# A change to a kernel

A Trainium2 kernel in raw Bass. Each change is traced through the code before it is run; then its result is given, and at the end why.

## The inputs

From the reference program:

~~~python
kernel_name = 'mk_perceiver_d1_seqx_r4_5b818a'
~~~

The reference program's inputs, by name, type and shape:

~~~text
x: float32 [2, 256, 256]
ctx_1024: float32 [2, 4096, 256]
L0_xattn_w_q: float32 [256, 1024]
L0_xattn_w_k: float32 [256, 1024]
L0_xattn_w_v: float32 [256, 1024]
L0_xattn_w_o: float32 [1024, 256]
L0_attn_wq: float32 [256, 256]
L0_attn_wk: float32 [256, 256]
L0_attn_wv: float32 [256, 256]
L0_attn_wo: float32 [256, 256]
L0_ffn_Wg: float32 [256, 8]
L0_ffn_bg: float32 [8]
L0_ffn_W1: float32 [8, 256, 256]
L0_ffn_b1: float32 [8, 256]
L0_ffn_W2: float32 [8, 256, 256]
L0_ffn_b2: float32 [8, 256]
~~~

## The kernel

This version passes the check below. Parts that the changes do not touch are left out, as marked.

~~~python
import math
from contextlib import ExitStack
import concourse.bass as bass
from concourse import mybir
FP32 = mybir.dt.float32
FP16 = mybir.dt.float16
BF16 = mybir.dt.bfloat16
ALU = mybir.AluOpType
ACT = mybir.ActivationFunctionType
AX = mybir.AxisListType
P = 128
B, TQ, TK, D = 2, 256, 4096, 256
T = B * TQ
NT = T // P
NC = D // P
# ... lines 16 to 18 left out
ORDER = tuple((hp, b) for b in range(B) for hp in range(3)) + tuple((i // 2, i % 2) for i in range(6, STEPS - 6)) + tuple(
    (hp, b) for b in range(B) for hp in range(HP - 3, HP))
DONE0 = STEPS - 3
FIRST1 = 3
SLOTS = TK // P
KCH = TK // 512
CS = 512 // P
# ... lines 26 to 31 stand in the diff
ES = 256.0
IQ = 11
DV = 7
# ... lines 35 to 37 left out
SCORE_BANKS = ((0, 1), (3, 4))
ACC = 2
FREE = 3
PK = 4
PV = 5
MX = 6
SIDE = 7
PERIODS = SLOTS // 4
PAIRS_A_STEP = SLOTS // 2
EARLY = 0
# ... lines 48 to 55 stand in the diff
OT_IN, Y_IN, SPLIT_V_IN, SPLIT_K_IN, Q_IN = 1, 2, 3, 4, 6
TURN_IN = {3: 0, 4: 1, 5: 2, 6: 3}
VARIANCE_IN, ROOT_IN, NORMALISED_IN, XT_IN = 3, 4, 5, 7
# ... lines 59 to 71 left out
XN_BANKS, GATE_BANKS, BEST_BANKS, SUM_BANKS = (2, 4), (3, 5), (3, 7), (0, 6)
# ... lines 73 to 76 left out
AVERAGE_AFTER = {4: (0, None), 6: (1, 0), 8: (2, 1), 9: (3, 2), 11: (None, 3)}
# ... lines 78 to 82 left out
UNIT_BANKS = ((6, 3), (0, 2))
NU = 2 * KCH
NP = 8
NX = 4
# ... lines 87 to 90 left out
def perceiver(nc, x, ctx, wq, wk, wv, wo, aq, ak, av, ao, gw, gb, w1, b1, w2, b2, out):
# ... lines 92 to 94 left out
    def sem(name):
        return stack.enter_context(nc.semaphore(name))
    with stack:
        ps = stack.enter_context(nc.psum_tensor("ps", [P, 8, 512], FP32))
        ctx_hi = sb("ctx_hi", [P, B, KCH, NC, 512], FP16)
        ctx_lo = sb("ctx_lo", [P, B, KCH, NC, 512], FP16)
# ... lines 101 to 117 left out
        xnT = sb("xnT", [P, NC, T])
# ... lines 119 to 138 left out
        raw1 = [m[:, 1, :, :, :].rearrange("p u c k -> p (u c k)").bitcast(FP32)
                .rearrange("p (u t d) -> p u t d", u=KCH, d=D) for m in (ctx_hi, ctx_lo)]
        p_raw = probs[:, 0:NX, :, :]
        p_hi = probs[:, NX:NP, :, :].rearrange("p n h q -> p (n h q)").bitcast(FP16) \
            .rearrange("p (n h q) -> p n h q", n=NP, h=2)
        p_lo = psums[:, :, :, :, :].rearrange("p b k h q -> p (b k h q)").bitcast(FP16) \
            .rearrange("p (n h q) -> p n h q", n=NP, h=2)
        copies = psums[:, :, :, :, :].rearrange("p b k h q -> p b k (h q)")
        nat = spare[:, :].bitcast(FP16).rearrange("p (n i w) -> p n i w", n=NAT, i=2)
        hi32 = ctx_hi[:, :, :, :, :].rearrange("p b u c k -> p (b u c k)").bitcast(FP32)
        lo32 = ctx_lo[:, :, :, :, :].rearrange("p b u c k -> p (b u c k)").bitcast(FP32)
        w1_p, w2_p = (m.bitcast(FP16).rearrange("p (i e c n) -> p i e c n", i=2, e=E, c=NC)
# ... lines 151 to 157 stand in the diff
        v32 = v_sb[:, :, :, :, :].rearrange("p n s h d -> p (n s h d)").bitcast(FP32)
        rqk = wqk_raw[:, :, :, :, :].rearrange("p b i c n -> p (b i c n)").bitcast(BF16) \
            .rearrange("p (i g t) -> p i g t", i=2, g=4)
        rq, rk = rqk[:, 0, :, :], rqk[:, 1, :, :]
        square = lo32[:, 1024:2048].rearrange("p (n t) -> p n t", n=4)
# ... lines 163 to 167 left out
        ratio = [k32[:, 0:2048].rearrange("p (k w) -> p k w", k=2),
                 k32[:, 2048:4096].rearrange("p (k w) -> p k w", k=2),
                 halves[:, 0, :, :],
                 lo32[:, 4096:6144].rearrange("p (k w) -> p k w", k=2),
                 v32[:, 0:2048].rearrange("p (k w) -> p k w", k=2),
                 halves[:, 1, :, :],
                 lo32[:, 6144:8192].rearrange("p (k w) -> p k w", k=2),
# ... lines 175 to 177 left out
        o_T = lo32[:, 1536:2048].rearrange("p (n q) -> p n q", n=2)
# ... lines 179 to 215 left out
        s_xc = sem("s_xc")
        s_tn = sem("s_tn")
        s_hc = sem("s_hc")
        s_lc = sem("s_lc")
# ... lines 220 to 271 left out
        s_tc = sem("s_tc")
        s_vec = sem("s_vec")
# ... lines 274 to 279 stand in the diff
        s_sq = sem("s_sq")
        s_nm = sem("s_nm")
# ... lines 282 to 310 left out
        def at_least(eng, semaphore, count):
            if not (isinstance(count, int) and count <= 0):
                eng.wait_ge(semaphore, count)
# ... lines 314 to 331 left out
        def split_context_high(act, i, halves=(0, 1)):
            b, u = divmod(i, KCH)
            if b == 0:
                act.wait_ge(s_ctx[u], 16)
            else:
                act.wait_ge(s_raw[u], 32)
            if i >= NAT + BY_PE:
                act.wait_ge(s_dh[i % NAT], 16)
            parts = raw_parts(i)
            for raw, tiles in [parts[h] for h in halves if h < len(parts)]:
                last = nc.scalar.activation(nat_part(i, 0, tiles), raw, ACT.Copy)
            if 1 in halves:
                last.then_inc(s_th, 1)
            else:
                last.then_inc(s_t2, 1)
        def split_context_low(eng, ops, i, halves=(0, 1)):
            if 1 in halves:
                eng.wait_ge(s_th, i - BY_PE + 1)
# ... lines 350 to 368 left out
        def row_bank(i, b):
            return ROW_BANKS[i % len(ROW_BANKS)] if b else PV
# ... lines 371 to 392 left out
        def tail_constants(pool):
# ... lines 394 to 399 left out
            for base, step, mult in ((0, -32, 1), (15, 32, -1)):
                done += 1
                pool.wait_ge(s_tc, done)
                nc.gpsimd.affine_select(out=head_rows[:, :], in_=head_rows[:, :],
                                        compare_op=ALU.is_ge, fill=0.0, base=base,
                                        pattern=[[step, 4]], channel_multiplier=mult) \
                    .then_inc(s_tc, 1)
            pool.wait_ge(s_tc, done + 1)
            for i, r in enumerate((16, 17)):
# ... lines 409 to 415 left out
            for e in range(E):
                i = nc.gpsimd.memset(rank[:, :, e], float(E - e))
# ... lines 418 to 426 stand in the diff
            for w, part in enumerate(parts):
                rows = slice(64 * w, 64 * w + 64)
                pool.wait_ge(s_tc, TC + 1 + 2 * product + w)
                nc.gpsimd.tensor_copy(
                    place[rows, part, :, :].rearrange("p g (j n) -> p g j n", j=4)
# ... lines 432 to 434 left out
        def tail_pool(pool):
            pool.wait_ge(s_pv, STEPS * SLOTS)
            for t in range(NT):
                nc.gpsimd.memset(vx[:, t, :, SD:SD + 1], 1.0)
                i = nc.gpsimd.memset(vx[:, t, :, SD + 1:32], 0.0)
# ... lines 440 to 444 left out
            for i in range(B * LAST):
                pool.wait_ge(s_hh, i + 1)
                nc.gpsimd.tensor_tensor(hid_p[:, i % 4, 1, :], hid_m[:, i % 4, :],
                                        hid_p[:, i % 4, 0, :], ALU.subtract).then_inc(s_hl, 1)
        def turn_weights(pe, w):
            if w == 0:
                pe.wait_ge(s_aw, 4 * 16)
# ... lines 452 to 457 stand in the diff
                                      a_raw[:, w, t, c * P:(c + 1) * P], ident[:, :])
            mm.then_inc(s_at, 1)
        def take_turned(act, w):
            act.wait_ge(s_at, w + 1)
            if w < 2:
# ... lines 463 to 474 stand in the diff
            pe.wait_ge(s_ln, (2 + b) * LN)
            for c in range(NC):
                for t in range(2):
                    mm = pe.transpose(ps[:, PV, (2 * c + t) * P:(2 * c + t + 1) * P],
                                      xn[:, 2 * b + t, c * P:(c + 1) * P], ident[:, :])
# ... lines 480 to 485 stand in the diff
        def qk(pe, i, b):
            w, g = divmod(i, 4)
# ... lines 488 to 506 stand in the diff
            pe.wait_ge(s_sq, 8 * b + i + 1)
            pe.matmul(ps[:, row_bank(i, b), 0:TQ], sel[:, w, :], square_of(i, b),
# ... lines 509 to 544 left out
        def distances(pe, m, b, g, kt, jj):
# ... lines 546 to 557 left out
            for i, (k_part, q_part) in enumerate(((0, 0), (0, 1), (1, 0))):
                for j in (2 * jj, 2 * jj + 1):
                    rows, bank = slice(32 * j, 32 * j + 32), UNIT_BANKS[b][jj] + j % 2
                    pe.matmul(ps[:, bank, 0:TQ], qkx[rows, 1, k_part, g, keys],
                              qkx[rows, 0, q_part, g, queries], start=(i == 0), stop=(i == 2))
            for j in (2 * jj, 2 * jj + 1):
                rows, bank = slice(32 * j, 32 * j + 32), UNIT_BANKS[b][jj] + j % 2
# ... lines 565 to 567 left out
        def tail_pe(pe, turn_last, last_output):
# ... lines 569 to 577 left out
            def project_output(b):
                pe.wait_ge(s_xc, NC + B + 2 * b + 1)
# ... lines 580 to 588 left out
            def logits(b):
                pe.wait_ge(s_xc, NC + B + 2 * b + 2)
# ... lines 591 to 597 left out
            def values(b):
                pe.wait_ge(s_xc, NC + b + 1)
# ... lines 600 to 604 left out
            pe.wait_ge(s_ac, 4)
# ... lines 606 to 638 left out
            for u, (m, gg, b, g, kt, jj) in enumerate(attn_units()[16:]):
                distances(pe, m, b, g, kt, jj)
                summed, turned = AVERAGE_AFTER.get(u, (None, None))
# ... lines 642 to 745 left out
        def split_experts_high(act, k):
# ... lines 747 to 752 left out
            nc.scalar.activation(high, raw, ACT.Copy, scale=ES).then_inc(s_eh, 1)
# ... lines 754 to 758 left out
        def squares(act, i, b):
# ... lines 760 to 762 left out
            nc.scalar.activation(square_of(i, b), ps[:, row_bank(i, b), 0:TQ], ACT.Square,
                                 scale=(1.0, 0.5)[i // 4]) \
# ... lines 765 to 776 left out
        def take_placed(act, b, g):
# ... lines 778 to 780 left out
            nc.scalar.activation(rq[:, g, :], ps[:, PLACE_BANKS[b][g % 2][0], 0:TQ],
                                 ACT.Copy).then_inc(s_pq, 1)
        def tail_act(act, take_turned_output):
            def take_values(b):
                act.wait_ge(s_vp, 2 * b + 2)
                for t in (2 * b, 2 * b + 1):
                    nc.scalar.activation(vx[:, t, :, 0:SD],
                                         ps[:, t, 0:D].rearrange("p (h d) -> p h d", d=SD),
                                         ACT.Copy).then_inc(s_vx, 1)
# ... lines 790 to 810 left out
            def weights(gg):
                act.wait_ge(s_lg, gg + 1)
                nc.scalar.activation(ratio[gg], ratio[gg], ACT.Exp, scale=-2.0).then_inc(s_wt, 1)
# ... lines 814 to 827 left out
            def take_average(gg):
# ... lines 829 to 831 left out
                nc.scalar.activation(o_T[:, gg % 2, :], ps[:, 4 + gg % 2, 0:TQ], ACT.Copy).then_inc(s_oe, 1)
            def take_turned(n, b, bank):
                act.wait_ge(s_xt, NC + B + n)
                nc.scalar.activation(xnT[:, :, b * TQ:(b + 1) * TQ],
                                     ps[:, bank, :].rearrange("p (c t) -> p c t", c=NC), ACT.Copy) \
                    .then_inc(s_xc, 1)
# ... lines 838 to 878 left out
            for k in range(B * LAST + 1):
# ... lines 880 to 888 left out
                if k >= 1:
# ... lines 890 to 892 left out
                    nc.scalar.activation(hid_p[:, (k - 1) % 4, 0, :], hid_m[:, (k - 1) % 4, :],
                                         ACT.Copy).then_inc(s_hh, 1)
# ... lines 895 to 900 left out
        def row_vectors(dve):
# ... lines 902 to 917 left out
            sign, value, first, temp = (rvec[:, i:i + 1] for i in range(6, 10))
            nc.vector.tensor_tensor(first, r0, r1, ALU.add)
            link(nc.vector.tensor_tensor(temp, r2, r3, ALU.add))
            nc.vector.tensor_scalar(value, rk_, 1e6, rq_, ALU.mult, ALU.add).then_inc(s_vec, 1)
# ... lines 922 to 929 left out
        def low_rows(dve, i, b):
# ... lines 931 to 933 left out
            nc.vector.scalar_tensor_tensor(
                qkx[:, w, 1, g, tokens], ps[:, row_bank(i, b), 0:TQ], vecs[:, 1 - w:2 - w],
                qkx[:, w, 0, g, tokens], ALU.add, ALU.subtract).then_inc(s_lx, 1)
# ... lines 937 to 965 left out
        def ratios(dve, m, gg, b, kt, jj):
# ... lines 967 to 978 left out
            part = head_part(gg, kt, slice(2 * jj, 2 * jj + 2)).rearrange("p (h q) -> p h q", h=2)
            nc.vector.tensor_scalar(part, pair[:, :, 0:TQ], 0.0, None, ALU.max).then_inc(s_rt, 1)
            dve.wait_ge(s_rt, 2 * m + 1)
            nc.vector.scalar_tensor_tensor(part, pair[:, :, TQ:2 * TQ], 1e6, part,
                                           ALU.min, ALU.mult).then_inc(s_rt, 1)
        def tail_dve(dve, variance, normalised):
# ... lines 985 to 990 left out
            def take_turned(n, b, bank):
                dve.wait_ge(s_xt, NC + B + n)
                nc.vector.tensor_copy(xnT[:, :, b * TQ:(b + 1) * TQ],
                                      ps[:, bank, :].rearrange("p (c t) -> p c t", c=NC)).then_inc(s_xc, 1)
            def take_normalised(b):
                dve.wait_ge(s_xt, NC + B + 2 * b + 2)
                turned = ps[:, XN_BANKS[b], :].rearrange("p (c t) -> p c t", c=NC)
                cols = slice(b * TQ, (b + 1) * TQ)
                nc.vector.tensor_copy(xnT_p[:, 0, :, cols], turned).then_inc(s_xh, 1)
                take_turned(2 * b + 2, b, XN_BANKS[b])
                dve.wait_ge(s_xh, b + 1)
                nc.vector.tensor_tensor(xnT_p[:, 1, :, cols], turned, xnT_p[:, 0, :, cols],
# ... lines 1003 to 1008 stand in the diff
                inverses(dve, 1, k)
            for g in range(4):
# ... lines 1011 to 1016 left out
            def normalise(b):
                dve.wait_ge(s_ot, 4 * (b + 1))
                o = ps[:, 6:8, :].rearrange("p t (h d) -> p t h d", h=SH)
                for t in range(2):
                    i = nc.vector.reciprocal(orec[:, b, t, :], o[:, t, :, SD])
                i.then_inc(s_dv, 1)
                dve.wait_ge(s_dv, DV + b + 1)
                for t in range(2):
                    i = nc.vector.tensor_tensor(
                        xn[:, 2 * b + t, :].rearrange("p (h d) -> p h d", h=SH), o[:, t, :, 0:SD],
                        orec[:, b, t, :].unsqueeze(2).to_broadcast([P, SH, SD]), ALU.mult)
                i.then_inc(s_on2, 1)
            for u, (m, gg, b, g, kt, jj) in enumerate(attn_units()[16:]):
# ... lines 1030 to 1069 left out
            def masked(k):
# ... lines 1071 to 1075 left out
                nc.vector.tensor_tensor(hid_m[:, k % 4, :], hid[:, k % 4, :],
                                        ps[:, MASK_BANKS[k // NC % E], 0:TQ],
                                        ALU.mult).then_inc(s_hm, 1)
            def add_experts(b):
                dve.wait_ge(s_yo, LAST * (b + 1))
                nc.vector.scalar_tensor_tensor(
                    x_sb[:, 2 * b:2 * b + 2, :].rearrange("p t c -> p (t c)"), ps[:, SUM_BANKS[b], :],
                    1.0 / ES, x_sb[:, 2 * b:2 * b + 2, :].rearrange("p t c -> p (t c)"),
                    ALU.mult, ALU.add).then_inc(s_x1, 1)
# ... lines 1085 to 1107 left out
        def _(sp):
# ... lines 1109 to 1127 left out
            def load_context(u):
                for i in range(2):
                    to = last_raw[:, 2 * i:2 * i + 2, :] if u == KCH - 1 else raw1[i][:, u + 1, :, :]
                    first = 4 * (u % 2) + 2 * i
                    sp.dma_start(to, chunks[1, u // 2, :, first:first + 2, :]).then_inc(s_raw[u], 16)
            def turn_context(i, low):
                b, u = divmod(i, KCH)
                def low_done(i):
                    if i < KCH + EARLY:
                        sp.wait_ge(s_tl, i - BY_PE + 1)
# ... lines 1138 to 1141 left out
                else:
                    sp.wait_ge(s_th, i - BY_PE + 1)
# ... lines 1144 to 1157 left out
            def step(n):
# ... lines 1159 to 1168 left out
                if n == DONE0:
                    sp.wait_ge(s_v, DONE0 * KCH)
# ... lines 1171 to 1189 left out
        def _(pe):
# ... lines 1191 to 1197 left out
            def project_q(n, par, b):
                at_least(pe, s_vl, (n - 2) * KCH + Q_IN + 1)
                pe.wait_ge(s_wqk[par], load_count(n, par, 32))
                for c in range(NC):
                    mm = pe.matmul(ps[:, q_bank(n), 0:TQ], wqk_raw[:, par, 0, c, :],
                                   xnT[:, c, b * TQ:(b + 1) * TQ],
                                   start=(c == 0), stop=(c == NC - 1))
                mm.then_inc(s_q, 1)
            def project_k(j, n, par, b, bank):
                if j == 0:
                    pe.wait_ge(s_wkl, n + 1)
                if n == FIRST1:
                    pe.wait_ge(s_dh[j], 32 if j >= BY_PE else 16)
                    pe.wait_ge(s_dl[j], 32 if j >= BY_PE else 16)
                keys = slice(512 * j, 512 * (j + 1))
                for c in range(NC):
                    for i, (w, y) in enumerate(((wk_hi, ctx_hi), (wk_hi, ctx_lo), (wk_lo, ctx_hi))):
                        mm = pe.matmul(ps[:, bank, :], w[:, par, c, :], y[:, b, j, c, :],
                                       start=(c == 0 and i == 0), stop=(c == 1 and i == 2))
                mm.then_inc(s_k, 1)
# ... lines 1218 to 1227 stand in the diff
                                          first_context(j)[0][:, t, c * P:(c + 1) * P], ident[:, :])
                mm.then_inc(s_tn, 1)
            def project_first_k(j, part):
                bank = (PV, PK)[j % 2]
                if part == 0:
                    at_least(pe, s_kl, j - 1)
                    if j == 0:
                        pe.wait_ge(s_wkl, 1)
                    if j < BY_PE:
                        pe.wait_ge(s_hc, j + 1)
                    else:
                        pe.wait_ge(s_dh[j], 16)
                    for w in (wk_hi, wk_lo):
                        for c in range(NC):
                            pe.matmul(ps[:, bank, :], w[:, 0, c, :], ctx_hi[:, 0, j, c, :],
                                      start=(w is wk_hi and c == 0), stop=False)
                    return
                if j < BY_PE:
                    pe.wait_ge(s_lc, j + 1)
                else:
                    pe.wait_ge(s_dl[j], 16)
                for c in range(NC):
                    mm = pe.matmul(ps[:, bank, :], wk_hi[:, 0, c, :], ctx_lo[:, 0, j, c, :],
# ... lines 1251 to 1256 left out
            def project_v(j, n, par, b, bank, halves=(0, 1)):
                if j == 0 and 0 in halves:
                    pe.wait_ge(s_wvl, n + 1)
                for t in [2 * half + i for half in halves for i in range(2)]:
                    toks = slice(t * P, (t + 1) * P)
                    k = 0
                    for c in range(NC):
                        for y, w in ((ctx_hi, wv_hi), (ctx_hi, wv_lo), (ctx_lo, wv_hi)):
                            mm = pe.matmul(ps[:, bank, t * P:(t + 1) * P], y[:, b, j, c, toks],
# ... lines 1266 to 1269 left out
            def maxima(u, n, par):
                j, t = divmod(u, 2)
                pe.wait_ge(s_kh, n * KCH + j + 1)
                if u == 0:
                    pe.wait_ge(s_qh, n + 1)
                if n:
                    pe.wait_ge(s_red, n * NU + u)
                else:
                    at_least(pe, s_red, u - 1)
                if (n, u) == (0, 0):
                    pe.wait_ge(s_ql, 1)
                if n and t == 0:
# ... lines 1282 to 1287 stand in the diff
                    pe.wait_ge(s_ya, STEPS - 2)
                bank = MX if n or t == 0 else SCORE_BANKS[0][0]
                for h in range(2):
                    rows = slice(64 * h, 64 * h + 64)
                    mm = pe.matmul(ps[:, bank + 1 - h, :], q_hi[rows, n % 3, t * P:(t + 1) * P],
                                   k_p[rows, par, 0, 512 * j:512 * (j + 1)], start=True, stop=True)
                mm.then_inc(s_mx, 1)
            def max_rows(n):
                pe.wait_ge(s_mn, n + 1)
                for t in range(2):
                    mm = pe.transpose(ps[:, SIDE, t * P:(t + 1) * P], m_neg[:, t, :], ident[:, :])
# ... lines 1299 to 1329 left out
            def scores(n, pair, par):
                for k in range(2):
                    s = 2 * pair + k
                    keys, cols = slice(s * P, (s + 1) * P), slice(k * TQ, (k + 1) * TQ)
                    for i, (k_part, q_part) in enumerate(((0, q_hi), (0, q_lo), (1, q_hi))):
# ... lines 1335 to 1346 left out
            def values_bank_free(n, q):
                at_least(pe, s_vl, n * KCH + q)
# ... lines 1349 to 1353 left out
                    pe.wait_ge(s_ya, n)
                if n + 2 < STEPS and q == Q_IN + 1:
# ... lines 1356 to 1361 stand in the diff
                    pe.wait_ge(s_lx, 8)
            def pv(g, s, n):
                pe.wait_ge(s_lo, g + 1)
                if s == 0:
                    at_least(pe, s_or, n)
# ... lines 1367 to 1386 left out
            def step(n):
                par, b, first = n % 2, ORDER[n][1], n == 0
                for q in range(PERIODS):
# ... lines 1390 to 1400 stand in the diff
                    m, j = divmod((n + 1) * KCH + q + 1, KCH)
                    if m < STEPS:
# ... lines 1403 to 1407 left out
                    if n == DONE0 and q in TURN_IN:
                        pe.wait_ge(s_red, (n + 1) * NU + 2 * q + 2)
                        turn_weights(pe, TURN_IN[q])
# ... lines 1411 to 1419 left out
                    if n == DONE0 + 1:
# ... lines 1421 to 1430 left out
            def last_step(n):
# ... lines 1432 to 1446 left out
                for pair in range(PAIRS_A_STEP):
# ... lines 1448 to 1454 left out
                    if pair in VALUES_AT:
                        j, parts = VALUES_AT[pair]
                        values_bank_free(n, j)
                        project_v(j, n, par, b, PV, parts)
# ... lines 1459 to 1465 left out
            pe.wait_ge(s_xc, NC)
            project_q(0, 0, 0)
# ... lines 1468 to 1474 stand in the diff
                if j + 1 < KCH:
                    for part in range(2):
                        project_first_k(j + 1, part)
                if j + 3 < BY_PE:
                    turn_first(j + 3)
                if BY_PE <= j < KCH - 1:
# ... lines 1481 to 1483 left out
                maxima(2 * j, 0, 0)
# ... lines 1485 to 1487 left out
                maxima(2 * j + 1, 0, 0)
# ... lines 1489 to 1497 left out
        def _(act):
            def split_k(n, par):
                act.wait_ge(s_wqk[par], load_count(n, par, 32))
                at_least(act, s_k, (n - 1) * KCH)
                nc.scalar.activation(wk_hi[:, par, :, :], wqk_raw[:, par, 1, :, :], ACT.Copy,
                                     scale=WS).then_inc(s_wkh, 1)
            def split_v(n, par):
                act.wait_ge(s_wv[par], load_count(n, par, 16))
                at_least(act, s_v, (n - 1) * KCH)
                nc.scalar.activation(wv_hi[:, par, :, :], wv_raw[:, par, :, :], ACT.Copy,
                                     scale=WS).then_inc(s_wvh, 1)
            def take_q(n):
                act.wait_ge(s_q, n + 1)
                nc.scalar.activation(q_hi[:, n % 3, :], ps[:, q_bank(n), 0:TQ], ACT.Copy) \
                    .then_inc(s_qh, 1)
            def take_k(j, n, par, bank):
                act.wait_ge(s_k, n * KCH + j + 1)
                nc.scalar.activation(k_p[:, par, 0, 512 * j:512 * (j + 1)], ps[:, bank, :], ACT.Copy) \
                    .then_inc(s_kh, 1)
            def take_v(j, n, bank):
                act.wait_ge(s_v, n * KCH + j + 1)
                at_least(act, s_pv, n * SLOTS + CS * (j - NV + 1))
                nc.scalar.activation(v_sb[:, j % NV, :, :, XD:2 * XD],
                                     ps[:, bank, :].rearrange("p (t h d) -> p t h d", t=CS, h=2),
                                     ACT.Copy).then_inc(s_vc, 1)
            def take_turned_output(n):
                act.wait_ge(s_tt, n + 1)
                at_least(act, s_yx, n)
                nc.scalar.activation(o_turn[:, :], ps[:, out_bank(n), 0:TQ], ACT.Copy).then_inc(s_te, 1)
            def take_max(n):
                act.wait_ge(s_mt, n + 1)
                nc.scalar.activation(m_row[:, n % 2, :], ps[:, SIDE, 0:TQ], ACT.Copy, scale=1.0 / MS) \
                    .then_inc(s_mr, 1)
# ... lines 1531 to 1540 stand in the diff
                if j == BY_PE:
                    act.wait_ge(s_kl, BY_PE)
                nc.scalar.activation(k_p[:, 0, 1, 512 * j:512 * (j + 1)], ps[:, (PV, PK)[j % 2], :], ACT.Copy) \
                    .then_inc(s_kl, 1)
            def exponentials(n, pair):
                done = n * PAIRS_A_STEP + pair
                act.wait_ge(s_sc, done + 1)
                at_least(act, s_lo, 2 * done - NX + 2)
                s, first = 2 * pair % NX, score_bank(n, pair, 0)
                nc.scalar.activation(p_raw[:, s:s + 2, :, :].rearrange("p k h q -> p h k q"),
                                     ps[:, first:first + 2, :].rearrange("p h (k q) -> p h k q", k=2),
                                     ACT.Exp, scale=XSCALE).then_inc(s_exp, 2)
            def high(n, s):
                g = n * SLOTS + s
                act.wait_ge(s_exp, 2 * (g // 2) + 2)
                at_least(act, s_pv, g - NP + 1)
                nc.scalar.activation(p_hi[:, s % NP, :, :], p_raw[:, s % NX, :, :], ACT.Copy) \
                    .then_inc(s_ah, 1)
            def step(n):
                par, first = n % 2, n == 0
# ... lines 1561 to 1597 left out
            def last_step(n):
# ... lines 1599 to 1605 left out
                for pair in range(PAIRS_A_STEP):
# ... lines 1607 to 1610 left out
                    if pair in VALUES_AT and 1 in VALUES_AT[pair][1]:
                        take_v(VALUES_AT[pair][0], n, PV)
# ... lines 1613 to 1616 left out
            nc.scalar.activation(ge[:, 0, 0:1], var[:, 0:1], ACT.Exp, scale=0.0)
            split_k(0, 0)
            turned_first(0)
            act.wait_ge(s_xt, NC)
# ... lines 1621 to 1633 stand in the diff
                if j == 3:
                    split_v(0, 0)
                if j == 4:
# ... lines 1637 to 1646 left out
        def _(dve):
# ... lines 1648 to 1659 left out
            def normalised(i, tiles):
# ... lines 1661 to 1664 left out
                ln_link(nc.vector.tensor_tensor(nw, r, r, ALU.mult), LN * i + 5)
                ln_link(nc.vector.tensor_tensor(nw, nw, v, ALU.mult), LN * i + 6)
                ln_link(nc.vector.tensor_scalar(nw, nw, -0.5, 1.5, ALU.mult, ALU.add), LN * i + 7)
                ln_link(nc.vector.tensor_tensor(r, r, nw, ALU.mult), LN * i + 8)
                for t in range(NT)[tiles]:
                    last = nc.vector.tensor_scalar(xn[:, t, :], x_sb[:, t, :], mv[:, t, 0:1],
                                                   rstd[:, t:t + 1], ALU.subtract, ALU.mult)
                last.then_inc(s_ln, 1)
# ... lines 1673 to 1683 stand in the diff
                    hi.rearrange("p c n -> p (c n)"), ALU.mult, ALU.subtract)
            def split_k(n, par):
                dve.wait_ge(s_wkh, n + 1)
                low_part(wk_lo[:, par, :, :], wqk_raw[:, par, 1, :, :], wk_hi[:, par, :, :]) \
                    .then_inc(s_wkl, 1)
            def split_v(n, par):
                dve.wait_ge(s_wvh, n + 1)
                low_part(wv_lo[:, par, :, :], wv_raw[:, par, :, :], wv_hi[:, par, :, :]) \
                    .then_inc(s_wvl, 1)
            def take_q(n):
                dve.wait_ge(s_qh, n + 1)
                nc.vector.tensor_tensor(q_lo[:, n % 3, :], ps[:, q_bank(n), 0:TQ], q_hi[:, n % 3, :],
                                        ALU.subtract).then_inc(s_ql, 1)
            def take_k(j, n, par, bank):
                keys = slice(512 * j, 512 * (j + 1))
                dve.wait_ge(s_kh, n * KCH + j + 1)
                nc.vector.tensor_tensor(k_p[:, par, 1, keys], ps[:, bank, :], k_p[:, par, 0, keys],
                                        ALU.subtract).then_inc(s_kl, 1)
            def maxima(u, n):
                j, t = divmod(u, 2)
                dve.wait_ge(s_mx, n * NU + u + 1)
                if u == 0:
                    at_least(dve, s_mn, n)
                bank = MX if n or t == 0 else SCORE_BANKS[0][0]
                nc.vector.tensor_reduce(m_part[:, j, t, :], ps[:, bank:bank + 2, :], AX.X, ALU.max) \
                    .then_inc(s_red, 1)
# ... lines 1710 to 1716 left out
            def take_v(j, n, bank):
                dve.wait_ge(s_vc, n * KCH + j + 1)
                chunk = v_sb[:, j % NV, :, :, :]
                nc.vector.tensor_tensor(chunk[:, :, :, 0:XD],
                                        ps[:, bank, :].rearrange("p (t h d) -> p t h d", t=CS, h=2),
                                        chunk[:, :, :, XD:2 * XD], ALU.subtract).then_inc(s_vl, 1)
# ... lines 1723 to 1749 left out
            def step(n):
                par, first = n % 2, n == 0
                for q in range(PERIODS):
# ... lines 1753 to 1758 left out
                    maxima(2 * q + 1, n + 1)
                    if q == PERIODS - 1:
                        take_max(n + 1)
                    if q == OT_IN and not first:
                        normalise(n - 1)
                    split_p(n * SLOTS + 4 * q + 1, 4 * q + 1)
                    if q == SPLIT_V_IN:
                        split_v(n + 1, 1 - par)
                    if q == SPLIT_K_IN and n + 2 < STEPS:
                        split_k(n + 2, par)
                    take_v(q, n, PV)
# ... lines 1770 to 1774 left out
                    if q == 0 and not first:
                        take_output(n - 1, n * SLOTS - 1)
                    if q == Y_IN and not first:
                        add_output(n - 1, ORDER[n - 1][1])
                    if q == Q_IN and n + 2 < STEPS:
                        take_q(n + 2)
# ... lines 1781 to 1786 stand in the diff
                    if n == DONE0 and q == NORMALISED_IN:
                        normalised(1, slice(0, 2))
                    if n == DONE0 + 1 and q in W1_IN:
                        split_experts_low(dve, W1_IN[q])
            def last_step(n):
# ... lines 1792 to 1810 left out
                for pair in range(PAIRS_A_STEP):
# ... lines 1812 to 1815 left out
                    if pair in VALUES_AT and 1 in VALUES_AT[pair][1]:
                        take_v(VALUES_AT[pair][0], n, PV)
# ... lines 1818 to 1821 left out
            dve.wait_ge(s_mz, 2)
            dve.wait_ge(s_x, 16)
# ... lines 1824 to 1835 stand in the diff
                    take_k(j + 1, 0, 0, (PV, PK)[(j + 1) % 2])
                maxima(2 * j + 1, 0)
# ... lines 1838 to 1844 stand in the diff
                step(n)
            last_step(STEPS - 1)
# ... lines 1847 to 1852 left out
        def _(pool):
# ... lines 1854 to 1861 left out
            nc.gpsimd.tensor_scalar(minus[:, :], ident[:, :], -1.0, None, ALU.mult).then_inc(s_const, 1)
            tail_constants(pool)
            for i in LOWS:
                if i >= BY_PE:
# ... lines 1866 to 1872 stand in the diff
                for s in range(SLOTS):
                    g = n * SLOTS + s
                    if n == DONE0 and s == ZERO_AT:
                        zero_rows(pool)
                    if n == DONE0 - 1 and s in PLACE_AT:
# ... lines 1878 to 1887 left out
                    at_least(pool, s_pv, g - NP + 1)
                    nc.gpsimd.tensor_tensor(p_lo[:, s % NP, :, :].rearrange("p h q -> p (h q)"),
                                            p_raw[:, s % NX, :, :].rearrange("p h q -> p (h q)"),
                                            p_hi[:, s % NP, :, :].rearrange("p h q -> p (h q)"),
                                            ALU.subtract).then_inc(s_lo, 1)
# ... lines 1893 to 1914 left out
~~~

## The check

Each version is built for the chip and then run in the instruction-level simulator with its race detector on. The run must end, and the outputs must be finite and agree with the reference within bounds. A version can fail by a data race, a semaphore race, a deadlock, NaN or inf, wrong values, a read of memory that it has not written, or a refusal by the build. The simulator fills memory that was never written with NaN and refuses most reads of bytes that still belong to an earlier tile.

## Change 1, to the kernel above

~~~diff
--- before.py
+++ after.py
@@ -26,6 +26,7 @@
 WS = 16.0
 XSCALE = XD ** -0.5 / WS
 MS = 256.0
+QS = 4.0
 SH, SD = 16, 16
 E, F = 8, 256
 EPS = 1e-5
@@ -48,8 +49,7 @@
 BY_PE = 4
 TURNED = ((2, 3), (0, 1))
 SECOND_Q, SECOND_K = 2, 3
-LOWS = (4, 2, 3, 5, 6, 7)
-BY_BANK = 2
+LOWS = (0, 1, 2, 4, 3, 5, 6, 7)
 SPLIT_AT = {g: (KCH + EARLY + g // 2, g % 2) for g in range(2 * (KCH - EARLY))}
 NAT = 8
 LEAD = 4
@@ -151,7 +151,7 @@
                       for m in (spare[:, 0:4096], hi32[:, 4096:8192]))
         w_raw = hi32[:, 0:4096]
         a_raw = lo32[:, 0:2048].rearrange("p (w t n) -> p w t n", w=4, t=NC)
-        aqk_T = lo32[:, 2048:4096].rearrange("p (w c h d) -> p w c h d", w=2, c=NC, h=SH)
+        aqk_T = lo32[:, 2048:4096].bitcast(FP16).rearrange("p (i w c h d) -> p i w c h d", i=2, w=2, c=NC, h=SH)
         avo_T = lo32[:, 0:1024].rearrange("p (w c n) -> p w c n", w=2, c=NC)
         k32 = k_p[:, :, :, :].rearrange("p b i k -> p (b i k)").bitcast(FP32)
         qkx = spare[:, 4096:8192].bitcast(FP16).rearrange("p (w i g t) -> p w i g t", w=2, i=2, g=4)
@@ -274,6 +274,8 @@
         s_vone = sem("s_vone")
         s_at = sem("s_at")
         s_ac = sem("s_ac")
+        s_al = sem("s_al")
+        s_bl = sem("s_bl")
         s_y = sem("s_y")
         s_x1 = sem("s_x1")
         s_qk = sem("s_qk")
@@ -418,9 +420,10 @@
             i.then_inc(s_tc, 1)
         def zero_rows(pool):
             pool.wait_ge(s_v, DONE0 * KCH)
-            for w in range(2):
-                for c in range(NC):
-                    i = nc.gpsimd.memset(aqk_T[:, w, c, :, SD:32], 0.0)
+            for part in range(2):
+                for w in range(2):
+                    for c in range(NC):
+                        i = nc.gpsimd.memset(aqk_T[:, part, w, c, :, SD:32], 0.0)
             i.then_inc(s_vone, 1)
         def place_product(pool, product):
             parts = ((0, 0), (0, 1), (1, 0), (0, 2), (1, 1), (2, 0))[product]
@@ -452,6 +455,7 @@
                 pe.wait_ge(s_ya, DONE0)
             else:
                 pe.wait_ge(s_ac, w)
+                pe.wait_ge(s_al, min(w, 2))
             for c in range(NC):
                 for t in range(NC):
                     mm = pe.transpose(ps[:, SIDE, (NC * c + t) * P:(NC * c + t + 1) * P],
@@ -463,12 +467,26 @@
                 if w == 0:
                     act.wait_ge(s_vone, 1)
                 nc.scalar.activation(
-                    aqk_T[:, w, :, :, 0:SD].rearrange("p c h d -> p (c h) d"),
+                    aqk_T[:, 0, w, :, :, 0:SD].rearrange("p c h d -> p (c h) d"),
                     ps[:, SIDE, :].rearrange("p (h d) -> p h d", d=SD),
-                    ACT.Copy, scale=(1.0, -2.0)[w]).then_inc(s_ac, 1)
+                    ACT.Copy, scale=(QS, -2.0 * QS)[w]).then_inc(s_ac, 1)
             else:
                 nc.scalar.activation(avo_T[:, w - 2, :, :].rearrange("p c n -> p (c n)"),
                                      ps[:, SIDE, :], ACT.Copy).then_inc(s_ac, 1)
+        def take_turned_low(dve, w):
+            dve.wait_ge(s_ac, w + 1)
+            nc.vector.scalar_tensor_tensor(
+                aqk_T[:, 1, w, :, :, 0:SD].rearrange("p c h d -> p (c h) d"),
+                ps[:, SIDE, :].rearrange("p (h d) -> p h d", d=SD), (QS, -2.0 * QS)[w],
+                aqk_T[:, 0, w, :, :, 0:SD].rearrange("p c h d -> p (c h) d"),
+                ALU.mult, ALU.subtract).then_inc(s_al, 1)
+        def batch_parts(b):
+            return xnT[:, :, (1 - b) * TQ:(2 - b) * TQ].bitcast(FP16).rearrange("p c (i t) -> p c i t", i=2)
+        def take_batch_low(dve, b):
+            dve.wait_ge(s_xc, NC + b + 1)
+            nc.vector.scalar_tensor_tensor(
+                batch_parts(b)[:, :, 1, :], ps[:, PV, :].rearrange("p (c t) -> p c t", c=NC), 1.0 / QS,
+                batch_parts(b)[:, :, 0, :], ALU.mult, ALU.subtract).then_inc(s_bl, 1)
         def transposes_batch(pe, b):
             if b == 0:
                 pe.wait_ge(s_vl, DONE0 * KCH + XT_IN + 1)
@@ -480,6 +498,8 @@
             mm.then_inc(s_xt, 1)
         def take_batch(act, b):
             act.wait_ge(s_xt, NC + b + 1)
+            nc.scalar.activation(batch_parts(b)[:, :, 0, :], ps[:, PV, :].rearrange("p (c t) -> p c t", c=NC),
+                                 ACT.Copy, scale=1.0 / QS)
             nc.scalar.activation(xnT[:, :, b * TQ:(b + 1) * TQ],
                                  ps[:, PV, :].rearrange("p (c t) -> p c t", c=NC), ACT.Copy) \
                 .then_inc(s_xc, 1)
@@ -488,19 +508,21 @@
             if b == 0:
                 pe.wait_ge(s_vl, (DONE0 + 1) * KCH + i + 1)
             if (b, i) == (0, 0):
-                pe.wait_ge(s_ac, 2)
-                pe.wait_ge(s_xc, NC + 1)
+                pe.wait_ge(s_al, 2)
+                pe.wait_ge(s_bl, 1)
             if (b, i) == (1, 0):
+                pe.wait_ge(s_bl, 2)
                 pe.wait_ge(s_xc, NC + 2)
                 pe.wait_ge(s_rt, 2 * 16)
                 pe.wait_ge(s_vl, STEPS * KCH)
             if b == 1 and i >= len(ROW_BANKS):
                 pe.wait_ge(s_lx, 8 * b + i - len(ROW_BANKS) + 1)
             for c in range(NC):
-                mm = pe.matmul(ps[:, row_bank(i, b), 0:TQ],
-                               aqk_T[:, w, c, 4 * g:4 * g + 4, :].rearrange("p h d -> p (h d)"),
-                               xnT[:, c, b * TQ:(b + 1) * TQ],
-                               start=(c == 0), stop=(c == NC - 1))
+                for k, (w_part, x_part) in enumerate(((0, 0), (0, 1), (1, 0))):
+                    mm = pe.matmul(ps[:, row_bank(i, b), 0:TQ],
+                                   aqk_T[:, w_part, w, c, 4 * g:4 * g + 4, :].rearrange("p h d -> p (h d)"),
+                                   batch_parts(b)[:, c, x_part, :],
+                                   start=(c == 0 and k == 0), stop=(c == NC - 1 and k == 2))
             mm.then_inc(s_qk, 1)
         def lengths(pe, i, b):
             w = i // 4
@@ -1003,6 +1025,7 @@
                                         ALU.subtract).then_inc(s_xl, 1)
             variance(2, slice(2, NT))
             normalised(2, slice(2, NT))
+            take_batch_low(dve, 1)
             for i in range(8):
                 low_rows(dve, i, 1)
             for k in range(IQ):
@@ -1218,10 +1241,7 @@
             def turn_first(j):
                 pe.wait_ge(s_ctx[j], 16)
                 if j >= 2:
-                    if j == 2:
-                        pe.wait_ge(s_lc, 1)
-                    else:
-                        pe.wait_ge(s_hc, j)
+                    pe.wait_ge(s_hc, 1 if j == 2 else j)
                 for c in range(NC):
                     for t in range(CS):
                         mm = pe.transpose(ps[:, TURNED[j == 1][c], t * P:(t + 1) * P],
@@ -1282,6 +1302,7 @@
                     pe.wait_ge(s_kl, n * KCH + j + 1)
                 if n == DONE0 + 1 and t == 0 and j - 1 in TURN_IN:
                     pe.wait_ge(s_ac, TURN_IN[j - 1] + 1)
+                    pe.wait_ge(s_al, min(TURN_IN[j - 1] + 1, 2))
                 if n == STEPS - 1 and t == 0 and j == OT_IN + 1:
                     pe.wait_ge(s_te, STEPS - 2)
                 if n == STEPS - 1 and t == 0 and j == Y_IN + 1:
@@ -1356,6 +1377,7 @@
                     pe.wait_ge(s_ql, n + 3)
                 if (n, q) == (DONE0 + 1, 0):
                     pe.wait_ge(s_xc, NC + 1)
+                    pe.wait_ge(s_bl, 1)
                 if n == DONE0 + 1:
                     at_least(pe, s_lx, q)
                 if n == DONE0 + 2:
@@ -1390,11 +1412,14 @@
                     at_least(pe, s_exp, 4 * (n * PERIODS + q))
                     if q == 0:
                         scores_begin(n)
-                    maxima(2 * q, n + 1, 1 - par)
+                    if not first or q:
+                        maxima(2 * q, n + 1, 1 - par)
                     shifts(n, (2 * q,))
                     scores(n, 2 * q, par)
                     shifts(n, (2 * q + 1,))
                     scores(n, 2 * q + 1, par)
+                    if first and q == 0:
+                        maxima(0, 1, 1)
                     maxima(2 * q + 1, n + 1, 1 - par)
                     values_bank_free(n, q)
                     project_v(q, n, par, b, PV)
@@ -1468,7 +1493,7 @@
             project_first_k(0, 1)
             turn_first(2)
             maxima(0, 0, 0)
-            pe.wait_ge(s_lc, BY_BANK)
+            pe.wait_ge(s_hc, 2)
             maxima(1, 0, 0)
             pe.wait_ge(s_const, 5)
             for j in range(KCH):
@@ -1531,10 +1556,8 @@
             def turned_first(j):
                 act.wait_ge(s_tn, j + 1)
                 turned = ps[:, TURNED[j == 1][0]:TURNED[j == 1][0] + 2, :]
-                high_part = nc.scalar.activation(ctx_hi[:, 0, j, :, :], turned, ACT.Copy)
-                if j < BY_BANK:
-                    high_part.then_inc(s_hc, 1)
-                    return
+                nc.scalar.activation(ctx_hi[:, 0, j, :, :], turned, ACT.Copy)
+                at_least(act, s_lc, j - 1)
                 nc.scalar.activation(copies[:, j % 2, :, :], turned, ACT.Copy).then_inc(s_hc, 1)
             def take_low_k(j):
                 act.wait_ge(s_kn, j - BY_PE + 1)
@@ -1621,13 +1644,12 @@
             for c in range(NC):
                 nc.scalar.activation(xnT[:, c, :], ps[:, MX + c, :], ACT.Copy).then_inc(s_xc, 1)
             turned_first(1)
-            split_context_high(act, BY_PE)
             take_q(0)
             for j in range(KCH):
                 take_k(j, 0, 0, (PV, PK)[j % 2])
                 if j + 2 < BY_PE:
                     turned_first(j + 2)
-                if 1 <= j < BY_PE:
+                if j < BY_PE:
                     split_context_high(act, BY_PE + j)
                 if j > BY_PE:
                     take_low_k(j - 1)
@@ -1673,11 +1695,6 @@
             def layernorm(i, tiles):
                 variance(i, tiles)
                 normalised(i, tiles)
-            def low_of_turned(j):
-                dve.wait_ge(s_hc, j + 1)
-                bank = TURNED[j == 1][0]
-                nc.vector.tensor_tensor(ctx_lo[:, 0, j, :, :], ps[:, bank:bank + 2, :], ctx_hi[:, 0, j, :, :],
-                                        ALU.subtract).then_inc(s_lc, 1)
             def low_part(lo, raw, hi):
                 return nc.vector.scalar_tensor_tensor(
                     lo.rearrange("p c n -> p (c n)"), raw.rearrange("p c n -> p (c n)"), WS,
@@ -1781,6 +1798,10 @@
                     if first and q == Q_IN:
                         dve.wait_ge(s_const, 4)
                         row_vectors(dve)
+                    if n == DONE0 and q in TURN_IN and TURN_IN[q] < 2:
+                        take_turned_low(dve, TURN_IN[q])
+                    if n == DONE0 and q == XT_IN:
+                        take_batch_low(dve, 0)
                     if n == DONE0 and q == VARIANCE_IN:
                         dve.wait_ge(s_ya, DONE0)
                         variance(1, slice(0, 2))
@@ -1824,12 +1845,12 @@
             variance(0, slice(0, NT))
             normalised(0, slice(0, NT))
             split_k(0, 0)
-            for j in range(BY_BANK):
-                low_of_turned(j)
             take_q(0)
             take_k(0, 0, 0, PV)
             for j in range(KCH):
                 maxima(2 * j, 0)
+                if j == 3:
+                    split_v(0, 0)
                 if j == 4:
                     split_k(1, 1)
                 if 1 <= j < BY_PE - 1:
@@ -1838,7 +1859,6 @@
                 if j == 0:
                     take_k(1, 0, 0, PK)
             take_max(0)
-            split_v(0, 0)
             take_k(0, 1, 1, SECOND_K)
             take_q(1)
             for n in range(STEPS - 1):
@@ -1866,7 +1886,6 @@
                     split_context_low(pool, nc.gpsimd, i)
                 else:
                     pool.wait_ge(s_hc, i + 1)
-                    pool.wait_ge(s_lc, i)
                     nc.gpsimd.tensor_tensor(ctx_lo[:, 0, i, :, :], copies[:, i % 2, :, :], ctx_hi[:, 0, i, :, :],
                                             ALU.subtract).then_inc(s_lc, 1)
             def step(n):
~~~

### Trace

1. Inventory, in the diff's order.
- Constants: `QS`; `LOWS` gains 0 and 1; `BY_BANK` goes.
- `aqk_T`: fp16 high and low parts in lo32 2048:4096. `s_al`, `s_bl` are new.
- `zero_rows` clears both parts.
- `turn_weights`, `take_turned`, `take_turned_low`: SIDE (bank 7), `s_ac`, `s_al`.
- `batch_parts`, `take_batch`, `take_batch_low`: PV (bank 5), the other batch's `xnT` columns, `s_xc`, `s_bl`.
- `qk`: three fp16 products per c, new waits. Tail DVE: a low call for b=1.
- `turn_first`, `turned_first`: waits on `s_hc` and `s_lc`; `copies` now serves j=0,1.
- `maxima`, `values_bank_free`: added waits.
- First period of step 0: `maxima(0, 1, 1)` moves behind two score pairs.
- Prologue: act split order, DVE `split_v` at j=3, DVE `low_of_turned` removed, Pool's `s_lc` wait removed.

2. Shape of `aqk_T`. 2048 fp32 words give 4096 fp16 elements, and 2·2·2·16·32 = 4096. The merge `(c h)` holds because c steps 16·32 = 512. The zero fill touches SD:32 of both parts, the writes touch 0:SD. Same bytes as before, so the neighbours `square` (1024:2048) and `a_raw` (0:2048) are untouched.

3. Operands. `take_turned_low` and `take_batch_low` each have one PSUM input (fp32), one fp16 SBUF input and an fp16 SBUF output. The Trainium skill's PSUM page allows VectorE at most one tensor input from PSUM; there is one. Both matmul operands are fp16 and N is 256, inside one bank. The flags start at (c=0,k=0) and stop at (c=1,k=2), one group. Scales: 4w times x/4 gives w·x, and -8w times x/4 gives -2wx, as before.

4. Do the turned weights keep bank 7 until the low part is taken? DVE waits `s_ac >= w+1` and increments `s_al`. PE for w=1 waits `s_ac 1`, `s_al 1`; w=2 waits 2, 2; w=3 waits 3, 2. The next-step maxima at j=4 wait `s_ac 1`, `s_al 1`; at j=5 they wait 2, 2; at j=6, 3 and 2. Every rewrite of the bank follows both readers.

5. Can that stall for ever? In period 3 of DONE0, PE's `turn_weights` waits `s_red (n+1)*NU + 8`, met by DVE's `maxima(7, n+1)`, which stands earlier in DVE's period 3 than `take_turned_low`. PE waits for `s_al 1` only in period 4. No cycle in the printed part.

6. `batch_parts(0)` lies in `xnT` columns 256:512, batch 1's. Is batch 1's input still wanted? DONE0 = STEPS-3, so the last query projection is for n=STEPS-1, two ahead of DONE0, around Q_IN=6. Period 7 waits `s_ql n+3` before using the values bank. `transposes_batch(0)` waits `s_vl DONE0*8+8`, so it follows that projection on PE. The tensor page says matmuls start and complete in order, so `s_xt NC+1` covers the read before act overwrites it.

7. Act writes the high part with no increment, then `xnT` with `s_xc`. ScalarE is strict FIFO and the second instruction carries completion, so `s_xc NC+b+1` on DVE covers the high part. PV is then protected by `s_bl 1` before `project_v(0)` of DONE0+1. `s_bl 1` comes from DVE at the end of period 7 of DONE0, after its `take_v(7)` supplies the count the transposes need. The exact place of the PE and act calls is left out.

8. b=1: `take_batch(1)` rewrites columns 256:512, where `batch_parts(0)` sat. PE's b=0 `qk` runs in step DONE0+1, before `transposes_batch(1)`, which needs `s_ln 3*LN` from the tail. That is ordered. The high part goes into columns 0:256, which `values(0)` also reads. Its place against `transposes_batch(1)` in lines 606 to 638 is left out; the values need only `s_xc NC+1`, available much earlier. `qk(0,1)` waits `s_bl 2`, and DVE's low call precedes `low_rows(0,1)`.

9. Prologue lows. Pool runs 0,1,2,4,3,5,6,7. Act's `copies[0]` for j=2 waits `s_lc 1`, `copies[1]` for j=3 waits `s_lc 2`; j=0,1 write first. Pool waits `s_hc i+1`, and is now the only incrementer of `s_lc`, so the removed `pool.wait_ge(s_lc, i)` had only ordered DVE's increments. `turn_first(2)` rewrites banks 2,3 after `s_hc 1`, whose instruction is act's last read; DVE no longer reads them. `maxima(1,0,0)` uses banks 0,1 after `s_hc 2`, for the same reason.

10. Progress there: PE `project_first_k(0,1)` waits `s_lc 1`, from Pool after `s_hc 1`. Act at j=0 takes k0, then `turned_first(2)` with `s_lc 1`, then split 4 (`s_th 1`). Pool's fourth item needs `s_th 1`, its fifth `s_hc 4`. `turned_first(3)` needs PE's `turn_first(3)`, waiting `s_hc 3`. All are met in turn. The split order remains 4,5,6,7.

11. DVE `split_v(0,0)` at j=3 waits `s_wvh 1`, from act's j=3 after `take_k(3)` (`s_k 4`). PE needs `s_kl 2` and `s_lc 4` for that, both already reachable. Then `split_k(1,1)` follows act's j=4. No cycle; `split_v` still precedes `take_k(0,1,1,3)`.

12. The moved `maxima(0,1,1)`. It waits `s_kh 9`, `s_qh 2`, `s_red 16` and, in the t==0 branch, `s_kl 9`. Formerly these stood before both score pairs. `s_kl 9` marks DVE's last read of SECOND_K, bank 3, and pair 1 writes SCORE_BANKS[1] = (3,4). Does another wait stand before `shifts(0,(1,))`? `s_exp 0` gives none. `s_mr`, if waited on, follows DVE's `take_max(0)`, which precedes `take_k(0,1,1,3)`, so it would not cover it. `scores_begin`, `shifts` and part of `scores` are left out, so the question stays open.

13. Values and liveness of that move: DVE's `maxima(0,1)` waits `s_mx 17`, which comes after pairs 0 and 1; those need act's output rather than later DVE work as far as printed. PE `maxima(1,1,1)` still follows `maxima(0,1,1)` and waits `s_red 17`. The counting stays the same.

14. Weighing. No printed line yields a certain failure. The riskiest new access is pair 1 of step 0 writing bank 3 while DVE may still read the key chunk in SECOND_K; only waits in omitted lines could close it, and a failure there would be a data race. Second is the high part over `xnT` 0:256 against `values(0)`. The other new accesses close, notably PV through `s_bl`. The forecast is a pass, with the bank 3 doubt kept.

Verdict before the run: it passes the check (chance of passing: 62 in 100).

### Result

The version passed the check. It also gave the right result on a Trainium2 chip.

## Why change 1 passed

A near version failed with a data race:

~~~text
PsumBankConflict: PSUM bank conflict (core 0): DVE READ(ps) and the earlier Activation READ(ps) both use PSUM bank 5, partitions 0-31, and nothing orders them: the earlier instruction is Activation instruction #909 and engine DVE is only synchronized with Activation instructions through #908.
Prior Instruction I-20277 : ACT Activation out=[dt.float32@xnT_set:[[1024, 128], [512, 2], [1, 256]]] in=[dt.float32@ps_set+2560:[[4096, 128], [1, 512]], 0, 1, 0] func=ActivationFunctionType.Copy  update:S[s_xc]++1
[cut]
~~~

From that version to this one (the hunks that bear on the fault; 11 others are left out):

~~~diff
--- before.py
+++ after.py
@@ -277,5 +276,4 @@
         s_ac = sem("s_ac")
         s_al = sem("s_al")
-        s_bh = sem("s_bh")
         s_bl = sem("s_bl")
         s_y = sem("s_y")
@@ -486,5 +484,5 @@
             return xnT[:, :, (1 - b) * TQ:(2 - b) * TQ].bitcast(FP16).rearrange("p c (i t) -> p c i t", i=2)
         def take_batch_low(dve, b):
-            dve.wait_ge(s_bh, b + 1)
+            dve.wait_ge(s_xc, NC + b + 1)
             nc.vector.scalar_tensor_tensor(
                 batch_parts(b)[:, :, 1, :], ps[:, PV, :].rearrange("p (c t) -> p c t", c=NC), 1.0 / QS,
@@ -502,5 +500,5 @@
             act.wait_ge(s_xt, NC + b + 1)
             nc.scalar.activation(batch_parts(b)[:, :, 0, :], ps[:, PV, :].rearrange("p (c t) -> p c t", c=NC),
-                                 ACT.Copy, scale=1.0 / QS).then_inc(s_bh, 1)
+                                 ACT.Copy, scale=1.0 / QS)
             nc.scalar.activation(xnT[:, :, b * TQ:(b + 1) * TQ],
                                  ps[:, PV, :].rearrange("p (c t) -> p c t", c=NC), ACT.Copy) \
~~~

The easiest place to break was the new DVE reader of PV, bank 5. `take_batch` has two Activation instructions that both read `ps[:, PV, :]`: the high part, then the copy into `xnT` that ends in `.then_inc(s_xc, 1)`. `take_batch_low` reads the same bank after `dve.wait_ge(s_xc, NC + b + 1)`, so both Activation reads have completed by then. `pe.wait_ge(s_bl, 1)` then holds PE back before it reuses PV in step DONE0+1.

The near version put `.then_inc(s_bh, 1)` on the first Activation, and DVE waited for `s_bh`. The message fits exactly. DVE is synchronized only through #908. The unordered #909 writes `xnT_set`, updates `s_xc` and reads `ps_set+2560`, which is 5·512, bank 5.

The rule is that two engines may not touch one PSUM bank and quadrant at once, two reads included. It comes from the message and from the Trainium skill's PSUM page, where a ScalarE read against a VectorE read raised the collision in 20 of 20 executes. So the near version would likely collide on a chip too (not run). The version after change 1 gave the right result on a chip.

The trace in hindsight. The forecast was right. Step 7 decided it only in part: it takes `s_xc NC+b+1` to cover the high part, and PV to be held by `s_bl`. It never asks whether the second Activation read of bank 5 can meet the DVE read, which is the real risk.



Steps 8, 12 and 13 rest partly on left-out lines, and so does "follows act's j=4" in step 11. The pass settles, for the simulator, the doubts about bank 3 and about `xnT` 0:256. It does not show which lines order them.

To carry over. When a second engine is made to read a PSUM bank that ScalarE reads in several instructions, with nothing between them that waits for the second engine's read, check that its wait covers the last of those reads, not merely the one that produced its other operand.
